# A change to a kernel

A Trainium2 kernel in raw Bass. Each change is traced through the code before it is run; then its result is given, and at the end why.

## The inputs

From the reference program:

~~~python
kernel_name = 'mk_adaln_attn_ffn_d1_seqx_r4_95f5b3'
~~~

The reference program's inputs, by name, type and shape:

~~~text
x: float32 [64, 64, 256]
condB_deltat: float32 [64]
itok_B_0_2: int32 [64]
L0_cond_amplitudes: float32 [64]
L0_cond_frequencies: float32 [64]
L0_attn_W_qkv: float32 [768, 256]
L0_attn_W_o: float32 [256, 256]
L0_attn_log_gamma: float32 [16]
L0_cond2_W1: float32 [256, 64]
L0_cond2_b1: float32 [64]
L0_cond2_v: float32 [64]
L0_ffn_clip_x: float32 [1]
L0_ffn_clip_down: float32 [1]
L0_ffn_w_gate: float32 [704, 256]
L0_ffn_w_up: float32 [704, 256]
L0_ffn_w_down: float32 [256, 704]
~~~

## The kernel

This version passes the check below. Parts that the changes do not touch are left out, as marked.

~~~python
from contextlib import ExitStack
import numpy as np
import concourse.bass as bass
from concourse import mybir
ALU = mybir.AluOpType
ACT = mybir.ActivationFunctionType
AX = mybir.AxisListType
F32 = mybir.dt.float32
BF16 = mybir.dt.bfloat16
I32 = mybir.dt.int32
I8 = mybir.dt.int8
RMAX = bass.bass_isa.ReduceOp.max
P = 128
B, S, D = 64, 64, 256
NH, DK = 16, 16
NA = 64
NI = 704
TOK = B * S
DC = D // P
HC = NH // DC
HW = D // 2
PP = 4
TG = PP * P
G = TOK // TG
NPAIR = TOK // P
IC = -(-NI // P)
LAST = IC - 1
IH = NI - LAST * P
TB = 1024
NB = TOK // TB
U = 2 * LAST + 1
LENT = (3, 7)
OWN = tuple(u for u in range(U) if u not in LENT)
TURN = [2 * i for i in range(LAST)] + [U - 1] + [2 * i + 1 for i in range(LAST)]
T_HALF = LAST + 1
T_LENT = (3, 4, 5)
QMAX = 127.0
LN_EPS = 1e-5
NEG = 1e30
TWO_PI = 2.0 * np.pi
# ... lines 41 to 43 left out
ROUND = 1.5 * 2.0**23
RSQRT_SEED = float(0x5F3759DF)
NEWTON = 3
def build(nc, x, deltat, kinds, amp, freq, w_qkv, w_o, log_gamma, w1, b1, v, clip_x, clip_down, w_gate, w_up, w_down, out):
    x_g = x.rearrange("b s d -> (b s) d").rearrange("(g p q) d -> g q p d", p=PP, q=P)
    out_c = out.rearrange("b s d -> (b s) d").rearrange("(n k q) d -> n q k d", k=2, q=P)
    x1_dram = nc.dram_tensor("x1_dram", [TOK, D], F32).ap()
    x1_g = x1_dram.rearrange("(g p q) d -> g q p d", p=PP, q=P)
    x1_c = x1_dram.rearrange("(n k q) d -> n q k d", k=2, q=P)
    with ExitStack() as ctx:
        def sb(name, shape, dt=F32):
            return ctx.enter_context(nc.sbuf_tensor(name, shape, dt))
        def sem(name):
            return ctx.enter_context(nc.semaphore(name))
        bank = [ctx.enter_context(nc.psum_tensor(f"bank{i}", [P, 512], F32)) for i in range(8)]
        arena = sb("arena", [P, NB * U * 512])
        at = [0]
        def carve(n):
            at[0] += n
            return arena[:, at[0] - n:at[0]]
        qblk = carve(DC * HC * TG).rearrange("p (c h t) -> p c h t", c=DC, h=HC)
        vpad = carve(PP * 2 * 512).rearrange("p (n b k) -> p n b k", n=PP, b=2)
        dec = carve(4 * 512).rearrange("p (i k) -> p i k", i=4)
        kT = carve(DC * TG).rearrange("p (c t) -> p c t", c=DC)
        ksq = carve(DC * TG).rearrange("p (c k) -> p c k", c=DC)
        xT = carve(DC * TG).rearrange("p (c t) -> p c t", c=DC)
        xrot = carve(PP * D).rearrange("p (n d) -> p n d", n=PP)
        x1T = carve(DC * TG).rearrange("p (c t) -> p c t", c=DC)
        yT = carve(2 * D).rearrange("p (r k) -> p r k", r=2)
        pT = carve(TG)
        tanhT = carve(TG)
        pblk = carve(PP * P).rearrange("p (n j) -> p n j", n=PP)
        rot = carve(2 * PP * HW).rearrange("p (r n d) -> p r n d", r=2, n=PP)
        hid = arena[:, :].rearrange("p (n k) -> p n k", k=512)
# ... lines 78 to 80 left out
        at_raw = [0]
        def raw(rows, cols, dt=F32):
            n = rows * cols * (1 if dt == I8 else 4) // 4
            at_raw[0] += n
            return pooled[:, at_raw[0] - n:at_raw[0]].bitcast(dt).rearrange("p (r d) -> p r d", r=rows)
# ... lines 86 to 93 left out
        early = xq_mem[:, :].bitcast(F32)
        mask = early[:, 0:NPAIR * S].rearrange("p (n l) -> p n l", n=NPAIR)
        decay = early[:, NPAIR * S:NPAIR * S + NH * S].rearrange("p (h t) -> p h t", h=NH)
        half_n = NPAIR // 2
        mask_t = early[:, 3072:4096].rearrange("p (n l) -> p n l", n=half_n)
        xin = sb("xin", [P, PP, D])
        xres = sb("xres", [P, PP, D])
        x1 = sb("x1", [P, PP, D])
        wT = sb("wT", [P, 3, DC, D])
        woT = sb("woT", [P, DC, D])
        w1_sb = sb("w1_sb", [P, DC, NA])
        b1_col = sb("b1_col", [NA, 1])
        v_col = sb("v_col", [NA, 1])
        v_rep = sb("v_rep", [P, S])
        gT = [sb(f"guT{i}", [P, DC, NI], BF16) for i in range(2)]
        gT5 = [sb(f"guT5{i}", [P, DC, 2, P], BF16) for i in range(2)]
        dT = sb("dT", [P, IC + 1, D], BF16)
        d_row = sb("d_row", [P, D])
        d_diag = sb("d_diag", [P, DC, P])
        ident = sb("ident", [P, P])
# ... lines 114 to 129 left out
        clip_s = sb("clip_s", [P, 3, 2])
        steps = sb("steps", [P, S])
        base = sb("base", [P, 5, S])
        cnt = sb("cnt", [P, NPAIR])
        var = sb("var", [P, DC, PP, HC])
        newton = sb("newton", [P, 3, DC * PP * HC])
        seed = sb("seed", [P, 2, DC * PP * HC], I32)
        rs = sb("rs", [P, PP, NH])
        rs_b = sb("rs_b", [P, 2, PP, NH])
        sm = sb("sm", [P, PP, S])
        ex = sb("ex", [P, PP, S])
        sm_c = sb("sm_c", [P, 4, PP])
        p_max = sb("p_max", [P, DC * G])
        x_sc = sb("x_sc", [P, 8])
        g_amax = sb("g_amax", [P, 2, IC])
        g_inv = sb("g_inv", [P, 2, IC])
        g_sc = sb("g_sc", [P, 2, IC])
        d_amax = sb("d_amax", [P, 3, DC])
        gu_x = sb("gu_x", [P, 2, IC])
        q8 = sb("q8", [P, 2, DC * 512], I8)
        silu = sb("silu", [P, 4, 512])
# ... lines 151 to 153 left out
        up = xin[:, :, :].rearrange("p n d -> p (n d)").rearrange("p (r k) -> p r k", r=2)
        q_a = silu[:, 3, :]
        h_max = sb("h_max", [P, NB, U])
        u_col = sb("u_col", [P, U])
        h_sc = sb("h_sc", [P, 8])
        k_col = sb("k_col", [P, IC])
        h8 = sb("h8", [P, U, 512], I8)
        early_t = h8[:, 0:8, :].rearrange("p u k -> p (u k)").bitcast(F32).rearrange("p (n l) -> p n l", n=half_n)
        ld_qkv, ld_o, ld_lg, ld_trig, ld_amp, ld_small, ld_d = sem("ld_qkv"), sem("ld_o"), sem("ld_lg"), sem("ld_trig"), sem("ld_amp"), sem("ld_small"), sem("ld_d")
        ld_gu = [sem("ld_gate"), sem("ld_up")]
        xin_in, xres_in, x1_out = sem("xin_in"), sem("xres_in"), sem("x1_out")
        pool_c, dve_c, act_c = sem("pool_chain"), sem("dve_chain"), sem("act_chain")
        consts = sem("consts")
        base_ok = sem("base_ok")
        zeros = sem("zeros")
        kinds_f = sem("kinds_f")
        masks_on = sem("masks_on")
        w_tr, w_ok, wk_ok = sem("w_tr"), sem("w_ok"), sem("wk_ok")
        ang_ok, trig_ok, pow_ok = sem("ang_ok"), sem("trig_ok"), sem("pow_ok")
        lg_abs, lg_exp, lg_one, lg_ln, lg_ok = (sem(n) for n in ("lg_abs", "lg_exp", "lg_one", "lg_ln", "lg_ok"))
        dec_arg, dec_exp, dec_ok = sem("dec_arg"), sem("dec_exp"), sem("dec_ok")
        g_sc_ok, d_sc_ok = sem("g_sc_ok"), sem("d_sc_ok")
        rot_c, rot_half, rot_done = sem("rot_chain"), sem("rot_half"), sem("rot_done")
        xT_tr, xT_ok = sem("xT_tr"), sem("xT_ok")
        k_mm, kT_ok, q_mm, qa_ok, q0_ok, q1_ok = (sem(n) for n in ("k_mm", "kT_ok", "q_mm", "qa_ok", "q0_ok", "q1_ok"))
        kn_tr, ksq_ok, v_mm, v_ok = sem("kn_tr"), sem("ksq_ok"), sem("v_mm"), sem("v_ok")
        attn_c, cond_c = sem("attn_chain"), sem("cond_chain")
        s_mm, dec_done, y_mm, yT_ok, o_mm, x1_done = (sem(n) for n in ("s_mm", "dec_done", "y_mm", "yT_ok", "o_mm", "x1_done"))
        x1T_tr, x1T_ok, w1_mm, tanh_ok, sv_mm = (sem(n) for n in ("x1T_tr", "x1T_ok", "w1_mm", "tanh_ok", "sv_mm"))
        s_sub, ex_ok, p_ok, p_tr, pT_ok, pl_mm, pl_cp, pl_ok = (sem(n) for n in ("s_sub", "ex_ok", "p_ok", "p_tr", "pT_ok", "pl_mm", "pl_cp", "pl_ok"))
        gu_int, gu_tr, gu_ok, d_int, d_tr, dT_ok, dg_ok, dr_mm, dr_ok = (
            sem(n) for n in ("gu_int", "gu_tr", "gu_ok", "d_int", "d_tr", "dT_ok", "dg_ok", "dr_mm", "dr_ok"))
        xm_ok, xm_all, xs_ok = sem("xm_ok"), sem("xm_all"), sem("xs_ok")
        q8_ok, xq_ok, xq0_ok, g_mm, u_mm, silu_ok = (sem(n) for n in ("q8_ok", "xq_ok", "xq0_ok", "g_mm", "u_mm", "silu_ok"))
        up_ok, h_ok, hl_ok = sem("up_ok"), sem("h_ok"), sem("hl_ok")
# ... lines 189 to 195 left out
        W_ORDER = [1, 0, 2, 3]
        TRIG, SMALL = 16 * 3, 16 * 6
        S_SEQ = [(0, 0), (1, 0), (0, 1), (1, 1), (2, 0), (2, 1), (3, 0), (3, 1)]
        S_SLOT = [0, 1, 2, 3, 0, 2, 1, 3]
        S_BANK = [7, 6, 4, 5]
        S_LAST = [max(i for i, (q, _) in enumerate(S_SEQ) if q == p) for p in range(PP)]
        def allowed(engine, link, i, scratch):
            m = mask[:, half_n * i:half_n * i + half_n, :]
            def by_kind(k):
                return kind[:, k, half_n * i:half_n * i + half_n].unsqueeze(2).to_broadcast([P, half_n, S])
            def cols(k):
                return base[:, k, :].unsqueeze(1).to_broadcast([P, half_n, S])
            link(engine.tensor_tensor(m, by_kind(0), cols(3), ALU.mult))
            link(engine.tensor_tensor(scratch, by_kind(1), cols(4), ALU.mult))
            link(engine.tensor_tensor(m, m, scratch, ALU.add))
            return engine.tensor_tensor(m, m, cols(2), ALU.add)
        def own(n, u):
            return len(OWN) * n + OWN.index(u) + 1
        def lent(n, u):
            return len(LENT) * n + LENT.index(u) + 1
        def made(engine, n, u):
            if u in OWN:
                engine.wait_ge(h_ok, own(n, u))
            else:
                engine.wait_ge(hl_ok, lent(n, u))
        def before(u):
            return (u - 4, False) if u >= 4 else (max(v for v in range(U) if v % 4 == u), True)
# ... lines 223 to 269 left out
        def _(pool):
            count = [0]
            def link(ins):
                count[0] += 1
                ins.then_inc(pool_c, 1)
                pool.wait_ge(pool_c, count[0])
# ... lines 276 to 297 left out
            def split_q(g):
                pool.wait_ge(qa_ok, g + 1)
                pool.tensor_tensor(qblk[:, 0, 0, :], q_a, hmask[:, 0:1].to_broadcast([P, TG]), ALU.mult).then_inc(q0_ok, 1)
                for h in range(1, HC):
                    pool.tensor_scalar(qblk[:, 0, h, :], q_a, hmask[:, h:h + 1], 1.0, ALU.mult, ALU.mult).then_inc(q0_ok, 1)
            def rotate(g):
# ... lines 304 to 312 left out
                pool.wait_ge(rot_c, 5 * g - 2)
                pool.tensor_tensor(xrot[:, :, 0:HW], rot[:, 0, :, :], rot[:, 1, :, :], ALU.subtract).then_inc(rot_half, 1)
                pool.wait_ge(rot_half, g)
                pool.tensor_tensor(rot[:, 0, :, :], xin[:, :, 0:HW], s, ALU.mult).then_inc(rot_c, 1)
                pool.tensor_tensor(rot[:, 1, :, :], xin[:, :, HW:D], c, ALU.mult).then_inc(rot_c, 1)
                pool.wait_ge(rot_c, 5 * g)
                pool.tensor_tensor(xrot[:, :, HW:D], rot[:, 0, :, :], rot[:, 1, :, :], ALU.add).then_inc(rot_done, 1)
            for b in range(2):
                half = slice(S * b, S * b + S)
# ... lines 322 to 325 left out
                link(pool.affine_select(out=base[half, 2, :], in_=base[half, 2, :], compare_op=ALU.not_equal, fill=0.0, base=0,
                                        pattern=[[1, S]], channel_multiplier=-1))
            pool.tensor_tensor(base[:, 3, :], base[:, 0, :], base[:, 2, :], ALU.subtract).then_inc(base_ok, 1)
            pool.tensor_tensor(base[:, 4, :], base[:, 1, :], base[:, 2, :], ALU.subtract).then_inc(base_ok, 1)
            pool.wait_ge(base_ok, 2)
            pool.wait_ge(dec_exp, 1)
            for b in range(2):
                half = slice(S * b, S * b + S)
                pool.affine_select(out=decay[half, :, :], in_=decay[half, :, :], compare_op=ALU.is_ge, fill=0.0, base=0,
                                   pattern=[[0, NH], [1, S]], channel_multiplier=-1).then_inc(dec_ok, 1)
                pool.wait_ge(dec_ok, b + 1)
            split_q(0)
# ... lines 338 to 345 left out
            with pool.Fori(1, G - 1) as g:
                split_q(g)
                rotate(g + 1)
            split_q(G - 1)
            pool.wait_ge(xm_ok, 1)
            pool.partition_all_reduce(x_sc[:, 1:2], x_sc[:, 0:1], P, RMAX).then_inc(xm_all, 1)
            with pool.Fori(0, NB) as n:
                for r, u in enumerate(LENT):
                    pool.wait_ge(up_ok, lent(n, u))
                    pool.tensor_tensor(hid[:, bass.ds(U * n + u, 1), :], up[:, r, :].unsqueeze(1), silu[:, u % 4, :].unsqueeze(1),
                                       ALU.mult).then_inc(hl_ok, 1)
            pool.wait_ge(hm_ok, 1)
            pool.partition_all_reduce(h_sc[:, 1:2], h_sc[:, 0:1], P, RMAX).then_inc(hm_all, 1)
            def add_up(n, tiles):
                for j in tiles:
                    pool.wait_ge(x1_in_ok[j], 16 * n + 16)
                    pool.wait_ge(sc_ok, 4 * n + j + 1)
                    pool.tensor_tensor(fin[:, j, :, :], fin[:, j, :, :], x1_in[:, j, :, :], ALU.add).then_inc(fin_ok[j], 1)
# ... lines 364 to 367 left out
        def _(act):
# ... lines 369 to 375 left out
            def weights(s, dst):
                act.wait_ge(w_tr, W_ORDER.index(s) + 1)
                act.activation(dst, bank[s][:, :].rearrange("p (c d) -> p c d", c=DC), ACT.Copy).then_inc(w_ok, 1)
            weights(0, wT[:, 0, :, :])
            count = [0]
            def link(ins):
                count[0] += 1
                ins.then_inc(act_c, 1)
                act.wait_ge(act_c, count[0])
            def integers(raw, ints_8, ints, inv, signal):
                for r in range(raw.shape[1]):
                    ins = act.activation(ints_8[:, r, :], raw[:, r, :], ACT.Identity, scale=inv[:, r:r + 1])
                link(ins)
                act.activation(ints, ints_8, ACT.Copy).then_inc(signal, 1)
            def body(g, attn, cond, first=False):
                c = g - 1
                if attn:
                    for k in range(DC):
                        act.wait_ge(xT_tr, DC * g + k + 1)
                        act.activation(xT[:, k, :], bank[k][:, :], ACT.Copy).then_inc(xT_ok, 1)
                if first:
                    weights(2, wT[:, 2, :, :])
# ... lines 398 to 400 left out
                if cond:
                    for k in range(DC):
                        act.wait_ge(x1T_tr, DC * c + k + 1)
                        act.activation(x1T[:, k, :], bank[2 + k][:, :], ACT.Copy).then_inc(x1T_ok, 1)
                if attn:
                    for k in range(DC):
                        act.wait_ge(k_mm, DC * g + k + 1)
                        act.activation(kT[:, k, :], bank[k][:, :], ACT.Copy).then_inc(kT_ok, 1)
                    act.wait_ge(q_mm, DC * g + 1)
                    act.activation(q_a, bank[4][:, :], ACT.Copy).then_inc(qa_ok, 1)
                    for k in range(DC):
                        act.wait_ge(kn_tr, DC * g + k + 1)
                        act.activation(ksq[:, k, :], bank[3 * (k + 1)][:, :], ACT.Square).then_inc(ksq_ok, 1)
                    act.wait_ge(q_mm, DC * g + DC)
                    for h in range(HC // 2):
                        act.activation(qblk[:, 1, h, :], bank[5][:, :], ACT.Identity, scale=hmask[:, h:h + 1]).then_inc(q1_ok, 1)
                if cond:
                    act.wait_ge(w1_mm, c + 1)
                    act.activation(tanhT[0:NA, :], bank[2][0:NA, :], ACT.Tanh, bias=b1_col[:, 0:1]).then_inc(tanh_ok, 1)
                if attn:
                    for h in range(HC // 2, HC):
# ... lines 422 to 425 left out
                def y_copy(p):
                    act.wait_ge(y_mm, PP * g + p + 1)
                    act.activation(yT[:, p % 2, :], bank[3 if p % 2 == 0 else 0][:, 0:D], ACT.Copy).then_inc(yT_ok, 1)
                if first:
                    act.wait_ge(ld_small, SMALL)
# ... lines 431 to 435 left out
                if cond:
                    act.wait_ge(p_tr, c + 1)
                    act.activation(pT, bank[2][:, :], ACT.Copy).then_inc(pT_ok, 1)
                if first:
                    act.wait_ge(g_sc_ok, 2)
# ... lines 441 to 445 left out
                if cond:
                    for k in range(DC):
                        act.wait_ge(pl_mm, DC * c + k + 1)
                        act.activation(pooledT[:, k, bass.ds(TG * c, TG)], bank[2 - k][:, :], ACT.Copy).then_inc(pl_cp, 1)
                if attn:
                    y_copy(2)
# ... lines 452 to 470 left out
            def quantize(i, k):
                act.activation(q8[:, k, :].rearrange("p (c t) -> p c t", c=DC), pooledT[:, :, bass.ds(512 * i, 512)],
                               ACT.Identity, scale=x_sc[:, 4:5]).then_inc(q8_ok, 1)
                act.wait_ge(q8_ok, i)
                act.activation(xq[:, :, bass.ds(512 * i, 512)], q8[:, k, :].rearrange("p (c t) -> p c t", c=DC),
                               ACT.Copy).then_inc(xq_ok, 1)
# ... lines 477 to 479 left out
            def gates(n, first, last):
                for u in range(U):
# ... lines 482 to 487 left out
                    if u in LENT:
                        act.wait_ge(u_mm, U * n + u + 1)
                        if not first:
                            act.wait_ge(hl_ok, lent(n - 1, u))
                        act.activation(up[:, LENT.index(u), :], bank[2 * (u % 4) + 1][:, :], ACT.Copy).then_inc(up_ok, 1)
                    if not last and u in (2, 6):
                        k = 0 if u == 2 else 1
# ... lines 495 to 502 left out
            def squeeze(n, first):
                for r, u in enumerate(TURN):
                    if first and r in T_LENT:
                        continue
                    if not first:
                        act.wait_ge(hq_ok, U * n + r + 1 - U)
                    act.activation(h8[:, r, :], hid[:, bass.ds(U * n + u, 1), :], ACT.Identity,
                                   scale=k_col[:, u // 2:u // 2 + 1]).then_inc(h8_ok, 1)
# ... lines 511 to 514 left out
        def _(pe):
# ... lines 516 to 522 left out
                last.then_inc(w_tr, 1)
            pe.wait_ge(ld_o, 16)
            for c in range(DC):
                for r in range(DC):
                    last = pe.transpose(bank[3][:, c * D + r * P:c * D + r * P + P], raw_o[:, r, c * P:c * P + P], ident[:, :])
            last.then_inc(w_tr, 1)
            pe.wait_ge(w_ok, 1)
            def scores(g, i):
                p, c = S_SEQ[i]
                if i == 0:
                    pe.wait_ge(q0_ok, HC * g + HC)
                elif i == 1:
                    pe.wait_ge(ksq_ok, DC * g + DC)
                elif i == 2:
                    pe.wait_ge(q1_ok, HC * g + HC)
                elif i >= 4:
                    pe.wait_ge(dec_done, 2 * PP * g + i - 3)
                for b in range(2):
                    t = p * P + b * S
                    last = pe.matmul(bank[S_BANK[i % 4]][S * b:S * b + S, :], kT[:, c, t:t + S], qblk[:, c, :, t:t + S],
                                     start=True, stop=True)
                last.then_inc(s_mm, 1)
            def values(g, p):
                pe.wait_ge(v_ok, 2 * PP * g + 2 * p + 2)
                pe.wait_ge(dec_done, 2 * PP * g + S_LAST[p] + 1)
                if p >= 2:
                    pe.wait_ge(yT_ok, PP * g + p - 1)
# ... lines 550 to 560 left out
                last.then_inc(y_mm, 1)
            def project(g, p, cond):
                pe.wait_ge(yT_ok, PP * g + p + 1)
                if p == 0:
# ... lines 565 to 574 left out
            def pool_rows(c, k):
                o = bank[2 - k]
                for p in range(PP):
                    last = pe.matmul(o[:, p * P:p * P + P], x1[:, p, k * P:k * P + P], pT[:, p * P:p * P + P], start=True, stop=True)
                last.then_inc(pl_mm, 1)
            def body(g, attn, cond, first):
                c = g - 1
                if attn:
                    pe.wait_ge(rot_done, g + 1)
                    for k in range(DC):
                        if first and k == 1:
                            pe.wait_ge(wk_ok, 1)
                        if not first and k == 0:
                            pe.wait_ge(yT_ok, PP * g)
# ... lines 589 to 594 left out
                    pe.wait_ge(x1_done, PP * c + PP)
                    pe.wait_ge(dr_ok, 1)
                    for k in range(DC):
                        for p in range(PP):
                            last = pe.transpose(bank[2 + k][:, p * P:p * P + P], x1[:, p, k * P:k * P + P], ident[:, :])
                        last.then_inc(x1T_tr, 1)
                def q_product(j):
                    for k in range(DC):
                        last = pe.matmul(bank[4 + j][:, :], wT[:, 0, k, j * P:j * P + P], xT[:, k, :], start=(k == 0), stop=(k == DC - 1))
                    last.then_inc(q_mm, 1)
                if attn:
                    pe.wait_ge(wk_ok, 1)
                    pe.wait_ge(xT_ok, DC * g + DC)
                    for j in range(DC):
                        for k in range(DC):
                            last = pe.matmul(bank[j][:, :], wT[:, 1, k, j * P:j * P + P], xT[:, k, :], start=(k == 0), stop=(k == DC - 1))
                        last.then_inc(k_mm, 1)
                    if not first:
                        pe.wait_ge(dec_done, 2 * PP * g)
                        pe.wait_ge(gu_ok, 12)
                    q_product(0)
                    if cond:
                        pe.wait_ge(x1T_ok, DC * c + DC)
                    if first:
                        pe.wait_ge(w_ok, 3)
                    pe.wait_ge(kT_ok, DC * g + DC)
                    for k in range(DC):
                        for p in range(PP):
                            last = pe.transpose(bank[3 * (k + 1)][:, p * P:p * P + P], kT[:, k, p * P:p * P + P], ident[:, :])
                        last.then_inc(kn_tr, 1)
                    q_product(1)
                if cond:
                    pe.wait_ge(x1T_ok, DC * c + DC)
                    for k in range(DC):
                        last = pe.matmul(bank[2][0:NA, :], w1_sb[:, k, :], x1T[:, k, :], start=(k == 0), stop=(k == DC - 1))
                    last.then_inc(w1_mm, 1)
                if attn:
                    for j in range(2):
                        for p in range(2 * j, 2 * j + 2):
                            for k in range(DC):
                                last = pe.matmul(bank[j][:, (p % 2) * D:(p % 2) * D + D], xT[:, k, p * P:p * P + P], wT[:, 2, k, :],
                                                 start=(k == 0), stop=(k == DC - 1))
                        last.then_inc(v_mm, 1)
                if cond:
                    pe.wait_ge(tanh_ok, c + 1)
                    by_batch = tanhT.rearrange("a (p b l) -> a b p l", b=2, l=S)
                    for b in range(2):
                        last = pe.matmul(bank[2][S * b:S * b + S, 0:PP * S], v_rep[:, :], by_batch[:, b, :, :], start=True, stop=True)
                    last.then_inc(sv_mm, 1)
# ... lines 644 to 754 left out
        def _(dve):
            count = [0]
            def link(ins):
                count[0] += 1
                ins.then_inc(dve_c, 1)
                dve.wait_ge(dve_c, count[0])
            dve.memset(pblk, 0.0).then_inc(dve_c, 1)
            dve.memset(tanhT[NA:P, :], 0.0).then_inc(dve_c, 1)
            dve.memset(v_rep[NA:P, :], 0.0).then_inc(dve_c, 1)
            for i in range(2):
                dve.memset(gT5[i][:, :, :, :], 0.0).then_inc(dve_c, 1)
            dve.memset(dT[:, LAST:IC + 1, :], 0.0).then_inc(dve_c, 1)
            count[0] += 6
            dve.wait_ge(ld_lg, 16)
            dve.tensor_scalar(lg[:, 4, :], lg[:, 0, :], -1.0, None, ALU.mult).then_inc(lg_abs, 1)
            dve.wait_ge(lg_abs, 1)
            dve.tensor_tensor(lg[:, 1, :], lg[:, 4, :], lg[:, 0, :], ALU.max).then_inc(lg_abs, 1)
            dve.wait_ge(lg_exp, 1)
            dve.tensor_scalar(lg[:, 2, :], lg[:, 2, :], 1.0, None, ALU.add).then_inc(lg_one, 1)
            dve.wait_ge(ld_trig, TRIG)
            for b in range(2):
# ... lines 776 to 785 left out
            link(dve.tensor_tensor(ang[:, 3, :], ang[:, 3, :], ang[:, 2, :], ALU.min))
            dve.tensor_scalar(ang[:, 3, :], ang[:, 3, :], np.pi / 2, None, ALU.add).then_inc(ang_ok, 1)
            dve.wait_ge(pow_ok, 1)
            dve.wait_ge(trig_ok, 2)
# ... lines 790 to 794 left out
            dve.tensor_tensor(rot[:, 0, :, :], left, cos, ALU.mult)
            dve.tensor_tensor(rot[:, 1, :, :], right, sin, ALU.mult).then_inc(dve_c, 1)
            dve.tensor_tensor(x1[:, :, 0:HW], left, sin, ALU.mult)
            dve.tensor_tensor(x1[:, :, HW:D], right, cos, ALU.mult).then_inc(dve_c, 1)
            count[0] += 2
            dve.wait_ge(dve_c, count[0] - 1)
            dve.tensor_tensor(xrot[:, :, 0:HW], rot[:, 0, :, :], rot[:, 1, :, :], ALU.subtract)
            dve.wait_ge(dve_c, count[0])
            dve.tensor_tensor(xrot[:, :, HW:D], x1[:, :, 0:HW], x1[:, :, HW:D], ALU.add).then_inc(rot_done, 1)
            dve.wait_ge(w_tr, 1)
            link(dve.tensor_copy(wT[:, 1, :, :], bank[1][:, :]))
            heads = wT[:, 1, :, :].rearrange("p c (h d) -> p (c h) d", d=DK)
            mean = newton[:, 0, 0:DC * NH]
            link(dve.tensor_reduce(mean, heads, AX.X, ALU.add))
            link(dve.tensor_scalar(mean, mean, 1.0 / DK, None, ALU.mult))
            dve.tensor_tensor(heads, heads, mean.unsqueeze(2).to_broadcast([P, DC * NH, DK]), ALU.subtract).then_inc(wk_ok, 1)
            dve.wait_ge(consts, 1)
            link(dve.tensor_scalar(steps[:, :], steps[:, :], 0.0, None, ALU.max))
            dve.wait_ge(lg_ln, 1)
            link(dve.tensor_scalar(lg[:, 1, :], lg[:, 0, :], 0.0, None, ALU.min))
            link(dve.tensor_tensor(lg[:, 4, :], lg[:, 1, :], lg[:, 3, :], ALU.subtract))
            dve.tensor_tensor(decay, steps[:, :].unsqueeze(1).to_broadcast([P, NH, S]),
                              lg[:, 4, :].unsqueeze(2).to_broadcast([P, NH, S]), ALU.mult).then_inc(dec_arg, 1)
            def scales(raw, amax, inv, signal):
                link(dve.tensor_reduce(amax, raw, AX.X, ALU.max, apply_absolute_value=True))
                link(dve.tensor_scalar(amax, amax, 1.0 / QMAX, None, ALU.mult))
                dve.reciprocal(inv, amax).then_inc(signal, 1)
            for i in range(2):
                dve.wait_ge(ld_gu[i], 16 * 3)
                scales(raw_gu[i], g_sc[:, i, :], g_inv[:, i, :], g_sc_ok)
            dve.wait_ge(ld_d, 16)
            scales(raw_d, d_amax[:, 0, :], d_amax[:, 1, :], d_sc_ok)
            dve.tensor_scalar(d_diag[:, 0, :], ident[:, :], d_amax[:, 0, 0:1], None, ALU.mult)
            dve.tensor_scalar(d_diag[:, 1, :], ident[:, :], d_amax[:, 0, 1:2], None, ALU.mult).then_inc(dg_ok, 1)
            dve.wait_ge(ld_small, SMALL)
            for b in range(2):
                ins = dve.tensor_copy(kind[S * b:S * b + S, 0, :], kind_i[S * b:S * b + S, :, b])
            link(ins)
            dve.tensor_scalar(kind[:, 1, :], kind[:, 0, :], 1.0, None, ALU.is_equal).then_inc(kinds_f, 1)
            dve.wait_ge(kinds_f, 1)
            dve.tensor_scalar(kind[:, 0, :], kind[:, 0, :], 0.0, None, ALU.is_equal).then_inc(kinds_f, 1)
            dve.tensor_scalar(v_rep[0:NA, :], ones[0:NA, 0:S], v_col[:, 0:1], None, ALU.mult).then_inc(dve_c, 1)
            dve.tensor_copy(identb[:, :], ident[:, :]).then_inc(dve_c, 1)
            count[0] += 2
            dve.wait_ge(zeros, 1)
            def decays(g, lo, hi):
                for i in range(lo, hi):
                    dve.wait_ge(s_mm, 2 * PP * g + i + 1)
                    c = S_SEQ[i][1]
                    dve.tensor_tensor(dec[:, S_SLOT[i], :], bank[S_BANK[i % 4]][:, :], decay[:, c * HC:c * HC + HC, :],
                                      ALU.mult).then_inc(dec_done, 1)
            def residual(g, p, first):
                dve.wait_ge(o_mm, PP * g + p + 1)
                if p == 0:
                    dve.wait_ge(xres_in, 16 * g + 16)
                    if not first:
                        dve.wait_ge(x1_out, 16 * g)
                dve.tensor_tensor(x1[:, p, :], bank[1 + p % 2][:, 0:D], xres[:, p, :], ALU.add).then_inc(x1_done, 1)
            A_LINKS = 2 + 1 + 2 + 3 * NEWTON + 2
            C_LINKS = 5
            def body(g, attn, cond, first):
                c = g - 1
                done = [0, 0]
                def step(ins):
                    done[0] += 1
                    ins.then_inc(attn_c, 1)
                    dve.wait_ge(attn_c, A_LINKS * g + done[0])
                def cstep(ins):
                    done[1] += 1
                    ins.then_inc(cond_c, 1)
                    dve.wait_ge(cond_c, C_LINKS * c + done[1])
                if attn:
                    for k in range(DC):
                        dve.wait_ge(ksq_ok, DC * g + k + 1)
                        step(dve.tensor_reduce(var[:, k, :, :].rearrange("p n h -> p (n h)"),
                                               ksq[:, k, :].rearrange("p (m d) -> p m d", d=DK), AX.X, ALU.add))
                    flat = var[:, :, :, :].rearrange("p c n h -> p (c n h)")
                    ve, y, t = newton[:, 0, :], newton[:, 1, :], newton[:, 2, :]
# ... lines 873 to 882 left out
                    for p in range(PP):
                        dve.wait_ge(v_mm, 2 * g + p // 2 + 1)
                        rows = bank[p // 2][:, (p % 2) * D:(p % 2) * D + D].rearrange("q (n o d) -> q n o d", o=2, d=DK)
                        for b in range(2):
# ... lines 887 to 889 left out
                if cond:
# ... lines 891 to 894 left out
                    dve.tensor_tensor(sm[:, :, :], sm[:, :, :], sm_c[:, 0, :].unsqueeze(2).to_broadcast([P, PP, S]),
                                      ALU.subtract).then_inc(s_sub, 1)
                if attn:
                    decays(g, 0, 3)
# ... lines 899 to 910 left out
                if cond:
                    for k in range(DC):
                        dve.wait_ge(pl_cp, DC * c + k + 1)
                        dve.tensor_reduce(p_max[:, bass.ds(DC * c + k, 1)], pooledT[:, k, bass.ds(TG * c, TG)], AX.X, ALU.max,
                                          apply_absolute_value=True).then_inc(pl_ok, 1)
                if attn:
                    for p in range(1, PP):
# ... lines 918 to 921 left out
            for c in range(DC):
                dve.wait_ge(gu_tr, c + 1)
                o = bank[4 + c][:, :].bitcast(BF16)
                dve.tensor_copy(gT[0][:, c, :], o[:, 0:NI]).then_inc(gu_ok, 1)
                for b in range(2):
                    dve.tensor_copy(gT5[0][:, c, b, IH * b:IH * b + IH], o[:, LAST * P:NI]).then_inc(gu_ok, 1)
            dve.wait_ge(dr_mm, 1)
            dve.tensor_copy(d_row[:, :], bank[2][:, 0:D]).then_inc(dr_ok, 1)
# ... lines 930 to 940 left out
            dve.wait_ge(pl_ok, DC * G)
            dve.tensor_reduce(x_sc[:, 0:1], p_max[:, :], AX.X, ALU.max).then_inc(xm_ok, 1)
            dve.wait_ge(xm_all, 1)
            link(dve.tensor_tensor(x_sc[:, 3:4], x_sc[:, 1:2], clip_s[:, 2, 0:1], ALU.mult))
            link(dve.reciprocal(x_sc[:, 4:5], x_sc[:, 3:4]))
            dve.tensor_scalar(gu_x[:, :, :], g_sc[:, :, :], x_sc[:, 3:4], None, ALU.mult).then_inc(xs_ok, 1)
            half_0 = q8[:, 0, :].rearrange("p (c t) -> p c t", c=DC)
            link(dve.tensor_scalar(half_0, pooledT[:, :, 0:512], x_sc[:, 4:5], None, ALU.mult))
            dve.tensor_copy(xq[:, :, 0:512], half_0).then_inc(xq0_ok, 1)
            dve.tensor_copy(u_col[:, 0:2 * LAST].rearrange("p (i o) -> p i o", o=2),
                            gu_x[:, 1, 0:LAST].unsqueeze(2).to_broadcast([P, LAST, 2]))
            link(dve.tensor_copy(u_col[:, U - 1:U], gu_x[:, 1, LAST:IC]))
            def largest(n, u):
                made(dve, n, u)
                dve.tensor_reduce(h_max[:, bass.ds(n, 1), u:u + 1], hid[:, bass.ds(U * n + u, 1), :], AX.X, ALU.max,
                                  apply_absolute_value=True).then_inc(hm_done, 1)
            LAG = 2
            def hidden(n):
                for u in range(U):
                    if u in OWN:
                        dve.wait_ge(silu_ok, U * n + u + 1)
                        dve.wait_ge(u_mm, U * n + u + 1)
                        dve.tensor_tensor(hid[:, bass.ds(U * n + u, 1), :], bank[2 * (u % 4) + 1][:, :].unsqueeze(1),
                                          silu[:, u % 4, :].unsqueeze(1), ALU.mult).then_inc(h_ok, 1)
                    if u >= LAG:
                        largest(n, u - LAG)
                for u in range(U - LAG, U):
                    largest(n, u)
# ... lines 969 to 975 left out
            link(dve.reciprocal(h_sc[:, 4:5], h_sc[:, 3:4]))
            dve.tensor_scalar(k_col[:, :], gu_x[:, 1, :], h_sc[:, 4:5], None, ALU.mult).then_inc(hs_ok, 1)
            dve.wait_ge(hs_ok, 1)
            for r in T_LENT:
                u = TURN[r]
                dve.tensor_scalar(h8[:, r, :], hid[:, u, :], k_col[:, u // 2:u // 2 + 1], None, ALU.mult).then_inc(h80_ok, 1)
            link(dve.tensor_scalar(d_row[:, :], d_row[:, :], h_sc[:, 3:4], None, ALU.mult))
            def widen(n, lo, hi, first=False):
                for r in range(lo, hi):
                    if first and r in T_LENT:
                        dve.wait_ge(h80_ok, T_LENT.index(r) + 1)
                    else:
                        dve.wait_ge(h8_ok, (r + 1 - sum(q < r for q in T_LENT)) if first else U * n + r + 1 - len(T_LENT))
                    dve.tensor_copy(hid_q[:, bass.ds(U * n + TURN[r], 1), 0:512], h8[:, r, :].unsqueeze(1)).then_inc(hq_ok, 1)
            def scale(n, tiles, first=False, last=False):
                for j in tiles:
                    dve.wait_ge(d_mm, 4 * n + j + 1)
                    if not first:
                        dve.wait_ge(out_ok[j], 16 * n)
                    dve.tensor_tensor(fin[:, j, :, :], bank[j][:, :].rearrange("p (k d) -> p k d", k=2),
                                      d_row[:, :].unsqueeze(1).to_broadcast([P, 2, D]), ALU.mult).then_inc(sc_ok, 1)
                    if last and j % 2:
                        dve.wait_ge(sc_ok, 4 * n + j + 1)
                        dve.wait_ge(x1_in_ok[j], 16 * n + 16)
                        dve.tensor_tensor(fin[:, j, :, :], fin[:, j, :, :], x1_in[:, j, :, :], ALU.add).then_inc(fin_ok[j], 1)
# ... lines 1001 to 1011 left out
_INS = {"x": "x", "deltat": "condB_deltat", "kinds": "itok_B_0_2", "amp": "L0_cond_amplitudes", "freq": "L0_cond_frequencies",
# ... lines 1013 to 1015 left out
def kernel(**inputs):
# ... lines 1017 to 1022 left out
    for arg, name in _INS.items():
        a = _np.ascontiguousarray(inputs[name])
        arrays[f"in_{arg}"] = a
        args[arg] = nc.dram_tensor(f"in_{arg}", a.shape, _mybir.dt.from_np(a.dtype), kind="ExternalInput").ap()
    args["out"] = nc.dram_tensor("out_0", (B, S, D), F32, kind="ExternalOutput").ap()
# ... lines 1028 to 1031 left out
~~~

## The check

Each version is built for the chip and then run in the instruction-level simulator with its race detector on. The run must end, and the outputs must be finite and agree with the reference within bounds. A version can fail by a data race, a semaphore race, a deadlock, NaN or inf, wrong values, a read of memory that it has not written, or a refusal by the build. The simulator fills memory that was never written with NaN and refuses most reads of bytes that still belong to an earlier tile.

## Change 1, to the kernel above

~~~diff
--- before.py
+++ after.py
@@ -6,6 +6,7 @@
 ACT = mybir.ActivationFunctionType
 AX = mybir.AxisListType
 F32 = mybir.dt.float32
+F32R = mybir.dt.float32r
 BF16 = mybir.dt.bfloat16
 I32 = mybir.dt.int32
 I8 = mybir.dt.int8
@@ -66,9 +67,8 @@
         dec = carve(4 * 512).rearrange("p (i k) -> p i k", i=4)
         kT = carve(DC * TG).rearrange("p (c t) -> p c t", c=DC)
         ksq = carve(DC * TG).rearrange("p (c k) -> p c k", c=DC)
-        xT = carve(DC * TG).rearrange("p (c t) -> p c t", c=DC)
+        xres, x1 = (carve(PP * D).rearrange("p (n d) -> p n d", n=PP) for _ in range(2))
         xrot = carve(PP * D).rearrange("p (n d) -> p n d", n=PP)
-        x1T = carve(DC * TG).rearrange("p (c t) -> p c t", c=DC)
         yT = carve(2 * D).rearrange("p (r k) -> p r k", r=2)
         pT = carve(TG)
         tanhT = carve(TG)
@@ -97,11 +97,11 @@
         half_n = NPAIR // 2
         mask_t = early[:, 3072:4096].rearrange("p (n l) -> p n l", n=half_n)
         xin = sb("xin", [P, PP, D])
-        xres = sb("xres", [P, PP, D])
-        x1 = sb("x1", [P, PP, D])
-        wT = sb("wT", [P, 3, DC, D])
+        wT, wT_lo = sb("wT", [P, 3, DC, D], F32R), sb("wT_lo", [P, 3, DC, D], F32R)
         woT = sb("woT", [P, DC, D])
+        xT, xT_lo, x1T, x1T_lo = (sb(n, [P, DC, TG], F32R) for n in ("xT", "xT_lo", "x1T", "x1T_lo"))
         w1_sb = sb("w1_sb", [P, DC, NA])
+        w1_hi, w1_lo = sb("w1_hi", [P, DC, NA], F32R), sb("w1_lo", [P, DC, NA], F32R)
         b1_col = sb("b1_col", [NA, 1])
         v_col = sb("v_col", [NA, 1])
         v_rep = sb("v_rep", [P, S])
@@ -133,15 +133,13 @@
         cnt = sb("cnt", [P, NPAIR])
         var = sb("var", [P, DC, PP, HC])
         newton = sb("newton", [P, 3, DC * PP * HC])
-        seed = sb("seed", [P, 2, DC * PP * HC], I32)
-        rs = sb("rs", [P, PP, NH])
+        seed = sb("seed", [P, 1, DC * PP * HC], I32)
         rs_b = sb("rs_b", [P, 2, PP, NH])
         sm = sb("sm", [P, PP, S])
         ex = sb("ex", [P, PP, S])
         sm_c = sb("sm_c", [P, 4, PP])
         p_max = sb("p_max", [P, DC * G])
         x_sc = sb("x_sc", [P, 8])
-        g_amax = sb("g_amax", [P, 2, IC])
         g_inv = sb("g_inv", [P, 2, IC])
         g_sc = sb("g_sc", [P, 2, IC])
         d_amax = sb("d_amax", [P, 3, DC])
@@ -157,8 +155,8 @@
         u_col = sb("u_col", [P, U])
         h_sc = sb("h_sc", [P, 8])
         k_col = sb("k_col", [P, IC])
-        h8 = sb("h8", [P, U, 512], I8)
-        early_t = h8[:, 0:8, :].rearrange("p u k -> p (u k)").bitcast(F32).rearrange("p (n l) -> p n l", n=half_n)
+        h8 = silu[:, :, :].rearrange("p u k -> p (u k)").bitcast(I8)[:, 0:U * 512].rearrange("p (u k) -> p u k", k=512)
+        early_t = dec[:, 0:2, :].rearrange("p u k -> p (u k)").rearrange("p (n l) -> p n l", n=half_n)
         ld_qkv, ld_o, ld_lg, ld_trig, ld_amp, ld_small, ld_d = sem("ld_qkv"), sem("ld_o"), sem("ld_lg"), sem("ld_trig"), sem("ld_amp"), sem("ld_small"), sem("ld_d")
         ld_gu = [sem("ld_gate"), sem("ld_up")]
         xin_in, xres_in, x1_out = sem("xin_in"), sem("xres_in"), sem("x1_out")
@@ -168,6 +166,7 @@
         zeros = sem("zeros")
         kinds_f = sem("kinds_f")
         masks_on = sem("masks_on")
+        xl_ok, x1l_ok, wl_ok, w1_ok = (sem(n) for n in ("xl_ok", "x1l_ok", "wl_ok", "w1_ok"))
         w_tr, w_ok, wk_ok = sem("w_tr"), sem("w_ok"), sem("wk_ok")
         ang_ok, trig_ok, pow_ok = sem("ang_ok"), sem("trig_ok"), sem("pow_ok")
         lg_abs, lg_exp, lg_one, lg_ln, lg_ok = (sem(n) for n in ("lg_abs", "lg_exp", "lg_one", "lg_ln", "lg_ok"))
@@ -405,12 +404,12 @@
                 if attn:
                     for k in range(DC):
                         act.wait_ge(k_mm, DC * g + k + 1)
-                        act.activation(kT[:, k, :], bank[k][:, :], ACT.Copy).then_inc(kT_ok, 1)
+                        act.activation(kT[:, k, :], bank[6 + k][:, :], ACT.Copy).then_inc(kT_ok, 1)
                     act.wait_ge(q_mm, DC * g + 1)
                     act.activation(q_a, bank[4][:, :], ACT.Copy).then_inc(qa_ok, 1)
                     for k in range(DC):
                         act.wait_ge(kn_tr, DC * g + k + 1)
-                        act.activation(ksq[:, k, :], bank[3 * (k + 1)][:, :], ACT.Square).then_inc(ksq_ok, 1)
+                        act.activation(ksq[:, k, :], bank[k][:, :], ACT.Square).then_inc(ksq_ok, 1)
                     act.wait_ge(q_mm, DC * g + DC)
                     for h in range(HC // 2):
                         act.activation(qblk[:, 1, h, :], bank[5][:, :], ACT.Identity, scale=hmask[:, h:h + 1]).then_inc(q1_ok, 1)
@@ -526,13 +525,24 @@
                 for r in range(DC):
                     last = pe.transpose(bank[3][:, c * D + r * P:c * D + r * P + P], raw_o[:, r, c * P:c * P + P], ident[:, :])
             last.then_inc(w_tr, 1)
-            pe.wait_ge(w_ok, 1)
+            pe.wait_ge(wl_ok, 1)
+            def parts(o, n, hi, lo, w_hi, w_lo, low_ready, signal, stationary_w):
+                def mm(w, x, k, start=False, stop=False):
+                    return pe.matmul(o, w(k), x(k), start=start, stop=stop) if stationary_w else pe.matmul(o, x(k), w(k), start=start, stop=stop)
+                for k in range(n):
+                    mm(w_hi, hi, k, start=(k == 0))
+                    mm(w_lo, hi, k)
+                low_ready()
+                for k in range(n):
+                    last = mm(w_hi, lo, k, stop=(k == n - 1))
+                if signal is not None:
+                    last.then_inc(signal, 1)
             def scores(g, i):
                 p, c = S_SEQ[i]
                 if i == 0:
                     pe.wait_ge(q0_ok, HC * g + HC)
                 elif i == 1:
-                    pe.wait_ge(ksq_ok, DC * g + DC)
+                    pe.wait_ge(kT_ok, DC * g + DC)
                 elif i == 2:
                     pe.wait_ge(q1_ok, HC * g + HC)
                 elif i >= 4:
@@ -598,43 +608,48 @@
                         for p in range(PP):
                             last = pe.transpose(bank[2 + k][:, p * P:p * P + P], x1[:, p, k * P:k * P + P], ident[:, :])
                         last.then_inc(x1T_tr, 1)
-                def q_product(j):
-                    for k in range(DC):
-                        last = pe.matmul(bank[4 + j][:, :], wT[:, 0, k, j * P:j * P + P], xT[:, k, :], start=(k == 0), stop=(k == DC - 1))
-                    last.then_inc(q_mm, 1)
-                if attn:
-                    pe.wait_ge(wk_ok, 1)
+                def low_x():
+                    pe.wait_ge(xl_ok, DC * g + DC)
+                def project_x(o, s, j, signal):
+                    cols = slice(j * P, j * P + P)
+                    parts(o, DC, lambda k: xT[:, k, :], lambda k: xT_lo[:, k, :], lambda k: wT[:, s, k, cols],
+                          lambda k: wT_lo[:, s, k, cols], low_x, signal, True)
+                if attn:
+                    if first:
+                        pe.wait_ge(wk_ok, 2)
+                    else:
+                        pe.wait_ge(dec_done, 2 * PP * g)
+                        pe.wait_ge(gu_ok, 12)
                     pe.wait_ge(xT_ok, DC * g + DC)
                     for j in range(DC):
-                        for k in range(DC):
-                            last = pe.matmul(bank[j][:, :], wT[:, 1, k, j * P:j * P + P], xT[:, k, :], start=(k == 0), stop=(k == DC - 1))
-                        last.then_inc(k_mm, 1)
-                    if not first:
-                        pe.wait_ge(dec_done, 2 * PP * g)
-                        pe.wait_ge(gu_ok, 12)
-                    q_product(0)
-                    if cond:
-                        pe.wait_ge(x1T_ok, DC * c + DC)
+                        project_x(bank[6 + j][:, :], 1, j, k_mm)
                     if first:
-                        pe.wait_ge(w_ok, 3)
+                        pe.wait_ge(wl_ok, 1)
+                    project_x(bank[4][:, :], 0, 0, q_mm)
                     pe.wait_ge(kT_ok, DC * g + DC)
                     for k in range(DC):
                         for p in range(PP):
-                            last = pe.transpose(bank[3 * (k + 1)][:, p * P:p * P + P], kT[:, k, p * P:p * P + P], ident[:, :])
+                            last = pe.transpose(bank[k][:, p * P:p * P + P], kT[:, k, p * P:p * P + P], ident[:, :])
                         last.then_inc(kn_tr, 1)
-                    q_product(1)
+                    project_x(bank[5][:, :], 0, 1, q_mm)
                 if cond:
                     pe.wait_ge(x1T_ok, DC * c + DC)
-                    for k in range(DC):
-                        last = pe.matmul(bank[2][0:NA, :], w1_sb[:, k, :], x1T[:, k, :], start=(k == 0), stop=(k == DC - 1))
-                    last.then_inc(w1_mm, 1)
-                if attn:
+                    pe.wait_ge(x1l_ok, DC * c + DC)
+                    if not attn or not first:
+                        pe.wait_ge(w1_ok, 1)
+                    parts(bank[2][0:NA, :], DC, lambda k: x1T[:, k, :], lambda k: x1T_lo[:, k, :], lambda k: w1_hi[:, k, :],
+                          lambda k: w1_lo[:, k, :], lambda: None, w1_mm, True)
+                if attn:
+                    if first:
+                        pe.wait_ge(wl_ok, 2)
+                        pe.wait_ge(w_ok, 3)
                     for j in range(2):
+                        pe.wait_ge(ksq_ok, DC * g + j + 1)
                         for p in range(2 * j, 2 * j + 2):
-                            for k in range(DC):
-                                last = pe.matmul(bank[j][:, (p % 2) * D:(p % 2) * D + D], xT[:, k, p * P:p * P + P], wT[:, 2, k, :],
-                                                 start=(k == 0), stop=(k == DC - 1))
-                        last.then_inc(v_mm, 1)
+                            tokens = slice(p * P, p * P + P)
+                            parts(bank[j][:, (p % 2) * D:(p % 2) * D + D], DC, lambda k: xT[:, k, tokens], lambda k: xT_lo[:, k, tokens],
+                                  lambda k: wT[:, 2, k, :], lambda k: wT_lo[:, 2, k, :], lambda: None,
+                                  v_mm if p % 2 else None, False)
                 if cond:
                     pe.wait_ge(tanh_ok, c + 1)
                     by_batch = tanhT.rearrange("a (p b l) -> a b p l", b=2, l=S)
@@ -802,12 +817,21 @@
             dve.wait_ge(dve_c, count[0])
             dve.tensor_tensor(xrot[:, :, HW:D], x1[:, :, 0:HW], x1[:, :, HW:D], ALU.add).then_inc(rot_done, 1)
             dve.wait_ge(w_tr, 1)
-            link(dve.tensor_copy(wT[:, 1, :, :], bank[1][:, :]))
-            heads = wT[:, 1, :, :].rearrange("p c (h d) -> p (c h) d", d=DK)
+            dve.wait_ge(rot_done, 1)
+            centred = x1[:, 0:DC, :]
+            link(dve.tensor_copy(centred, bank[1][:, :].rearrange("p (c d) -> p c d", c=DC)))
+            heads = centred.rearrange("p c (h d) -> p (c h) d", d=DK)
             mean = newton[:, 0, 0:DC * NH]
             link(dve.tensor_reduce(mean, heads, AX.X, ALU.add))
             link(dve.tensor_scalar(mean, mean, 1.0 / DK, None, ALU.mult))
-            dve.tensor_tensor(heads, heads, mean.unsqueeze(2).to_broadcast([P, DC * NH, DK]), ALU.subtract).then_inc(wk_ok, 1)
+            link(dve.tensor_tensor(heads, heads, mean.unsqueeze(2).to_broadcast([P, DC * NH, DK]), ALU.subtract))
+            dve.tensor_copy(wT[:, 1, :, :], centred).then_inc(wk_ok, 1)
+            dve.wait_ge(wk_ok, 1)
+            dve.tensor_tensor(wT_lo[:, 1, :, :], centred, wT[:, 1, :, :].bitcast(F32), ALU.subtract).then_inc(wk_ok, 1)
+            def low_weights(i, s, hi, lo):
+                dve.wait_ge(w_ok, i + 1)
+                dve.tensor_tensor(lo, bank[s][:, :].rearrange("p (c d) -> p c d", c=DC), hi.bitcast(F32), ALU.subtract).then_inc(wl_ok, 1)
+            low_weights(0, 0, wT[:, 0, :, :], wT_lo[:, 0, :, :])
             dve.wait_ge(consts, 1)
             link(dve.tensor_scalar(steps[:, :], steps[:, :], 0.0, None, ALU.max))
             dve.wait_ge(lg_ln, 1)
@@ -815,6 +839,12 @@
             link(dve.tensor_tensor(lg[:, 4, :], lg[:, 1, :], lg[:, 3, :], ALU.subtract))
             dve.tensor_tensor(decay, steps[:, :].unsqueeze(1).to_broadcast([P, NH, S]),
                               lg[:, 4, :].unsqueeze(2).to_broadcast([P, NH, S]), ALU.mult).then_inc(dec_arg, 1)
+            def low_x(g):
+                for k in range(DC):
+                    dve.wait_ge(xT_ok, DC * g + k + 1)
+                    dve.tensor_tensor(xT_lo[:, k, :], bank[k][:, :], xT[:, k, :].bitcast(F32), ALU.subtract).then_inc(xl_ok, 1)
+            low_x(0)
+            low_weights(1, 2, wT[:, 2, :, :], wT_lo[:, 2, :, :])
             def scales(raw, amax, inv, signal):
                 link(dve.tensor_reduce(amax, raw, AX.X, ALU.max, apply_absolute_value=True))
                 link(dve.tensor_scalar(amax, amax, 1.0 / QMAX, None, ALU.mult))
@@ -833,6 +863,10 @@
             dve.tensor_scalar(kind[:, 1, :], kind[:, 0, :], 1.0, None, ALU.is_equal).then_inc(kinds_f, 1)
             dve.wait_ge(kinds_f, 1)
             dve.tensor_scalar(kind[:, 0, :], kind[:, 0, :], 0.0, None, ALU.is_equal).then_inc(kinds_f, 1)
+            dve.tensor_copy(w1_hi[:, :, :], w1_sb[:, :, :]).then_inc(dve_c, 1)
+            count[0] += 1
+            dve.wait_ge(dve_c, count[0])
+            dve.tensor_tensor(w1_lo[:, :, :], w1_sb[:, :, :], w1_hi[:, :, :].bitcast(F32), ALU.subtract).then_inc(w1_ok, 1)
             dve.tensor_scalar(v_rep[0:NA, :], ones[0:NA, 0:S], v_col[:, 0:1], None, ALU.mult).then_inc(dve_c, 1)
             dve.tensor_copy(identb[:, :], ident[:, :]).then_inc(dve_c, 1)
             count[0] += 2
@@ -863,6 +897,12 @@
                     done[1] += 1
                     ins.then_inc(cond_c, 1)
                     dve.wait_ge(cond_c, C_LINKS * c + done[1])
+                if attn and not first:
+                    low_x(g)
+                if cond:
+                    for k in range(DC):
+                        dve.wait_ge(x1T_ok, DC * c + k + 1)
+                        dve.tensor_tensor(x1T_lo[:, k, :], bank[2 + k][:, :], x1T[:, k, :].bitcast(F32), ALU.subtract).then_inc(x1l_ok, 1)
                 if attn:
                     for k in range(DC):
                         dve.wait_ge(ksq_ok, DC * g + k + 1)
~~~

### Trace

1. Hunks in order.
- `F32R` name added.
- Arena: `xT` and `x1T` (1024 floats each) leave; `xres` and `x1` (1024 each) enter.
- `wT` becomes F32R. New: `wT_lo`, `xT`, `xT_lo`, `x1T`, `x1T_lo`, `w1_hi`, `w1_lo`.
- `seed` loses a row; `rs` and `g_amax` go.
- `h8` becomes a view of `silu`; `early_t` a view of `dec[:, 0:2]`.
- Semaphores `xl_ok`, `x1l_ok`, `wl_ok`, `w1_ok` added.
- ACT: `kT` read from banks 6, 7; `ksq` from banks 0, 1.
- PE: `parts`, three-term products; waits moved.
- DVE: centred K weights in `x1`, low parts of weights, x, x1 and w1.

2. Arena sum in floats: qblk 8192, vpad 4096, dec 2048, kT 1024, ksq 1024, xres 1024, x1 1024, xrot 1024, yT 512, pT 512, tanhT 512, pblk 512, rot 1024, together 22528. With U = 11 and NB = 4 the arena is 4*11*512 = 22528. It fits exactly. Outside it the growth is 23552 added less about 14384 removed, near 9 KiB; the total cannot be formed.

3. Low weights. ACT's `weights(0, ...)` brings `w_ok` to 1, `weights(2, ...)` to 2. `low_weights(0, 0, ...)` waits 1 and `low_weights(1, 2, ...)` waits 2, giving `wl_ok` 1 and 2. PE waits `wl_ok` 1 before overwriting bank 0, `wk_ok` 1 before bank 1 (its one read precedes that through `link`), and `wl_ok` 2 plus `w_ok` 3 before the v products and all later printed uses of banks 2 and 3. Each bank is released by its last reader.

4. Centred weights in `x1`. `x1` was read by the add that increments `rot_done`; `dve.wait_ge(rot_done, 1)` closes that. `wk_ok` 1 orders the rounding against the subtraction, and PE waits `wk_ok` 2 before K. The residual writes `x1` only after `o_mm`, which follows that PE wait. Closed.

5. Can start-up deadlock? DVE reaches `low_x(0)` after `dec_arg`, so an ACT wait on `dec_arg` can be met. `low_x(0)` needs `xT_ok`, which needs PE transposes under `wl_ok` 1 and `wk_ok` 1, both already given. PE's high terms need no `xl_ok`; `low_ready()` then waits 2, and `low_x(0)` gives 2. ACT lines 369-375 and 398-400 are left out; no printed line forms a cycle.

6. Steady group g = 3. Banks 6 and 7: PE waits `dec_done` 24, so all earlier scores are read. K products signal `k_mm` 7, 8, and ACT copies to `kT_ok` 8. PE waits 8 before transposing into banks 0, 1, whose readers are ACT (`xT_ok` 8) and DVE (`xl_ok` 8, waited in `low_x`). Scores 0 and 1 write banks 7 and 6 only after that `kT_ok`. Replacing `ksq_ok` by `kT_ok` at score 1 is right because bank 6 no longer holds the transposes. The v products write bank j after `ksq_ok` 7 + j. Closed.

7. Buffer reuse. `xT` is rewritten by ACT after `xT_tr` of the next group, which PE issues after its v products; MATMULs complete in program order, as the Trainium skill's TensorE page states. `xT_lo` follows `xT_ok`. `x1T_lo` takes the same path: PE waits `x1l_ok` 2c+2 before overwriting bank 2. In the last body (g = G = 8, c = 7) that is 16, from eight pairs. `w1_ok` is waited before w1.

8. Operands. Both matmul sides are F32R; DVE and ACT write these tiles as F32R, and subtraction reads the high part through an F32 bitcast. Each low subtraction has one PSUM tensor input, within the Trainium skill's PSUM limit. Accumulation starts once and stops once per group, and the halves of a v bank run one after the other.

9. `h8` in `silu`: 11*512 = 5632 bytes of 8192. DVE writes `h8` after `hs_ok`, which follows the maximum over all `hid`, so all products reading `silu` are complete. ACT's wait before `squeeze` is left out, but `k_col` must be ready under `hs_ok`.

10. `early_t` in `dec`: the caller of `allowed` is left out. Its timing against `decays` cannot be decided. Uses of the removed `rs`, `g_amax` and second `seed` row are likewise not visible in print.

11. New arena lifetime of `xres`. It starts at float 16384, hid rows 32 and 33 (n=2,u=10 and n=3,u=0). DVE itself waits `xres_in` and reads it in `residual`; after the last group those reads precede the `pl_ok` chain. No later load is implied. Closed.

12. Lifetime of `x1`: floats 17408 to 18431, hid rows 34 and 35, which are n=3, u=1 and u=2, both in OWN and written by DVE. In the groups its readers are PE (transposes and `pool_rows`) and the DMA that stores to `x1_dram`. PE closes through `pl_mm`, `pl_cp` and `pl_ok` 16.

13. What closes the last store? Stores count 16 per group. `dve.wait_ge(x1_out, 16 * g)` in `residual` at g = 7 waits 112, which covers stores 0 to 6. The eighth store reaches 128. DVE's later waits include `x1T_ok`, `pl_cp`, `pl_ok`, `xm_all`, `silu_ok`, `u_mm`, `h_ok` and `hl_ok`; none of their printed producers waits `x1_out` 128. Reloads of x1 would wait for it, but `x1_in_ok` is used only in the residual adds, after `hid` is filled.

14. Could elapsed time close it? The store is issued long before n=3, but the Trainium skill's DMA page says the ordering available is the completion semaphore. Formerly `x1` was a separate tensor, so no such wait was needed; the diff adds none. Lines 930-940 could hold one; no printed line does.

15. Ranking. Bank rotation, counters and low-part ordering close. The remaining fault is the final `x1` store being read by DMA while DVE's hidden rows 34 and 35 overwrite it with no printed ordering. Second is the unseen use of `early_t` over `dec`. The forecast is a data race, moderated by the omitted lines.

Verdict before the run: it fails with a data race (chance of passing: 42 in 100).

### Result

The version failed with a data race.

~~~text
RaceCondition: Single-core race (core 0)
WRITE(arena) without proper synchronization with prior op READ(arena) that updates x1_out to 128, but this WRITE only waited on x1_out >= 112. The prior op is SDMA packets on HWDGE queue of SP (qSPDynamicHW) engines 0,1,2,3,4,5,6,7,8,9,10,11,12,13,14,15 (#44 on engine 0).
Prior Instruction I-100 :  SP DMACopy wait:S[x1_done]>=32 out=[dt.float32@x1_dram_set+917504:[[256, 128], [32768, 4], [1, 256]]] in=[dt.float32@arena_set+17408:[[22528, 128], [256, 4], [1, 256]]] queue=qSPDynamicHW mode=Copy oob_is_err=True cce_op=AluOpType.bypass single_packet=False ant_dge_precooked=True  update:S[x1_out]+=16
Current Instruction I-2802 : DVE TensorTensor out=[dt.float32@arena_set:R[DVE_tmp_2807][[22528, 128], [1, 512]]] in=[dt.float32@bank3_set:[[512, 128], [1, 512]], dt.float32@silu_set+512:[[2048, 128], [1, 512]]] op=AluOpType.mult  update:S[h_ok]++1
~~~

## Trying a fix

Step 13 found this. The prior op is the eighth `x1` store, `x1_out` to 128, reading `arena` from float 17408. The current DVE product signals `h_ok`, and its `x1_out` wait stops at 112. DVE needs 16 * G = 128 before `hidden`.

~~~diff
--- before.py
+++ after.py
@@ -995,4 +995,5 @@
                 dve.tensor_reduce(h_max[:, bass.ds(n, 1), u:u + 1], hid[:, bass.ds(U * n + u, 1), :], AX.X, ALU.max,
                                   apply_absolute_value=True).then_inc(hm_done, 1)
+            dve.wait_ge(x1_out, 16 * G)
             LAG = 2
             def hidden(n):
~~~

DVE writes both rows over `x1`, 34 and 35, so its own wait for 128 orders every such product after the last store. That store waits only for `x1_done` 32, given earlier by DVE, so no cycle arises. `xres` needs nothing more, since `residual` waits `xres_in` 128. No space is added. The remaining risk is a later fault hidden by this one, in `h8` over `silu` or in left-out lines; passing is likely. Chance of passing: 86 in 100.

The patched version passed the check.

The run confirms that the added wait closes the reported race and that no further fault shows in the simulator; the patched version was not run on a chip. The patch cures the fault and keeps the whole change. The wait stands ahead of all of DVE's hidden products, although only rows 34 and 35 need it. The printed code shows no other place to mend.

## Why change 1 failed

The deciding rule is that a DMA's data is done only at its full semaphore count, so a wait that covers seven stores says nothing of the eighth. Before the change `x1` had its own SBUF tensor, which `hid` never reused. The gap exists on a chip too: a late store would send hidden values to `x1_dram`. Rows 0 to 33 are written first, but that does not order the store.

The trace in hindsight. Steps 12 and 13 decided it: they name the rows and the missing count, and both hold.

Step 8 is false in "Each low subtraction has one PSUM tensor input": the K subtraction (`centred`, `wT`) and the `w1_lo` subtraction have none, both inputs being SBUF.

Steps 14 and 15 left open that unseen lines might hold the wait; the message settles that none does. Step 10's doubt about `rs`, `g_amax` and `seed` is settled, since the program built and ran. Its doubt about `early_t` over `dec` rests on left-out lines; the patched version keeps that layout and passed. Step 9 also leans on left-out lines for ACT's wait before `squeeze`; that layout passed as well.

To carry over. When a buffer that a DMA reads is moved into memory that later tiles reuse, compare the wait before the first overlapping write with the count after the last store, since a wait made for reuse inside the loop need not cover the last store.
